# A change to a kernel

A Trainium2 kernel in raw Bass. Each change is traced through the code before it is run; then its result is given, and at the end why.

## The inputs

From the reference program:

~~~python
kernel_name = 'mk_conv_attn_hybrid_d2_conv_nchw256_r2_5fb6e2'
~~~

The reference program's inputs, by name, type and shape:

~~~text
x: float32 [8, 128, 32, 32]
L0_conv_bn_gamma: float32 [128]
L0_conv_bn_beta: float32 [128]
L0_conv_bn_mean: float32 [128]
L0_conv_bn_var: float32 [128]
L0_conv_dw_w: float32 [128]
L0_conv_pw_w: float32 [384, 128]
L0_conv_out_w: float32 [128, 128]
L0_conv_out_b: float32 [128]
L1_attn_w_qkv: float32 [384, 128]
L1_attn_w_proj: float32 [128, 128]
L1_attn_qn_w: float32 [2]
L1_attn_kn_w: float32 [2]
L1_ffn_Wr: float32 [128, 8]
L1_ffn_br: float32 [8]
L1_ffn_W1: float32 [8, 128, 128]
L1_ffn_b1: float32 [8, 128]
L1_ffn_g1: float32 [8, 128]
L1_ffn_be1: float32 [8, 128]
L1_ffn_m1: float32 [8, 128]
L1_ffn_v1: float32 [8, 128]
L1_ffn_W2: float32 [8, 128, 128]
L1_ffn_b2: float32 [8, 128]
L1_ffn_g2: float32 [8, 128]
L1_ffn_be2: float32 [8, 128]
L1_ffn_m2: float32 [8, 128]
L1_ffn_v2: float32 [8, 128]
L1_ffn_Wo: float32 [8, 128, 128]
L1_ffn_bo: float32 [8, 128]
~~~

## The kernel

This version passes the check below. Parts that the changes do not touch are left out, as marked.

~~~python
from contextlib import ExitStack
import concourse.bass as bass
from concourse import mybir
F32 = mybir.dt.float32
BF16 = mybir.dt.bfloat16
I32 = mybir.dt.int32
ACT = mybir.ActivationFunctionType
ALU = mybir.AluOpType
AX_X = mybir.AxisListType.X
ds = bass.ds
P = 128
B = 8
H = W = 32
T = H * W
HALF = T // 2
NT = T // P
NH0 = 4
D0 = P // NH0
NH1 = P // 2
NHB = B * NH1
NE = 8
HG = 4
NG = NHB // HG
BN_EPS0 = 1e-5
LN_EPS = 1e-5
RMS_EPS = 1e-6
BN_EPS = 1e-3
# ... lines 28 to 31 left out
INC = 16
QS = 256
STEPS = T // QS
SUB = 8
TURN = 2 * STEPS * SUB
GK = W
# ... lines 38 to 67 left out
HR = P // HG
# ... lines 69 to 92 left out
VC = HALF // NT
# ... lines 94 to 116 left out
PARAMS = ["L1_ffn_b1", "L1_ffn_g1", "L1_ffn_be1", "L1_ffn_m1", "L1_ffn_v1",
          "L1_ffn_b2", "L1_ffn_g2", "L1_ffn_be2", "L1_ffn_m2", "L1_ffn_v2"]
VECTORS = ["L0_conv_bn_gamma", "L0_conv_bn_beta", "L0_conv_bn_mean", "L0_conv_bn_var",
           "L0_conv_dw_w", "L0_conv_out_b"]
NPR = NE * len(PARAMS) + len(VECTORS)
def hybrid_kernel(nc, a, out):
    x_v = a["x"].rearrange("b c h w -> c b (h w)")
# ... lines 124 to 130 left out
    with ExitStack() as ctx:
        def sb(name, shape, dt=F32):
            return ctx.enter_context(nc.sbuf_tensor(name, shape, dt))
        def sem(name):
            return ctx.enter_context(nc.semaphore(name))
        X = sb("X", [P, B, T])
        WT = sb("WT", [P, 8 * P])
        ident = sb("ident", [P, P])
        mean_w = sb("mean_w", [P, P])
        causal = sb("causal", [P, P])
        PT = sb("PT", [P, NPR])
# ... lines 142 to 150 left out
        class Cut:
            def __init__(self, at=0):
                self.at = at
            def __call__(self, shape, dt=F32):
# ... lines 155 to 166 left out
                if len(shape) > 1:
                    ap = ap.rearrange("p (" + " ".join(names) + ") -> p " + " ".join(names),
                                      **dict(zip(names[1:], shape[1:])))
# ... lines 170 to 176 stand in the diff
        parts[0:2] = [cut([6, T], BF16) for _ in range(2)]
        rest0 = [cut([T]) for _ in range(2)]
        cut = Cut()
        E0 = [cut([NT, NH0, QS]) for _ in range(2)]
        K1, K2 = [[cut([NH0, T], BF16) for _ in range(2)] for _ in range(2)]
        Q1, Q2 = [[cut([NH0, HALF], BF16) for _ in range(2)] for _ in range(2)]
        V0 = [cut([T]) for _ in range(2)]
        RS = [cut([NH0, QS], BF16) for _ in range(2)]
        sums = cut([QS])
        rec = cut([QS])
        rec_rest = cut([QS])
        rec_parts = cut([3, QS], BF16)
        maxima = cut([2, NH0, GK], BF16)
        spread = cut([NT, P], BF16)
        window = cut([2 * GK - RB])
        identb = cut([P], BF16)
        cut = Cut()
        V1 = [cut([NT, VW])]
        Qs, Ks = [[cut([T], BF16) for _ in range(2)] for _ in range(2)]
# ... lines 196 to 219 left out
        cut = Cut(64 * 1024)
        xc0, sq0 = [cut([T]) for _ in range(2)]
        cut = Cut(80 * 1024)
# ... lines 223 to 225 left out
        cut = Cut(104 * 1024)
# ... lines 227 to 230 left out
        cut = Cut(in_p)
        wB = cut([NE, T])
        h1 = [cut([HALF]) for _ in range(2)]
        cut = Cut(in_h)
        bias_w, wT = [cut([T]) for _ in range(2)]
        cut = Cut()
        h2_first = [cut([HALF]) for _ in range(10)]
        cut = Cut(in_v)
        h2_first += [cut([HALF]) for _ in range(6)]
        cut = Cut(in_pl)
        pieces = [cut([KP, HALF]) for _ in range(PIECES // 2)]
        W2, Wo = [cut([NE, P]) for _ in range(2)]
        cut = Cut()
        pieces += [cut([KP, HALF]) for _ in range(PIECES // 2)]
        cut = Cut(in_c_late)
        h2w = [cut([HALF]) for _ in range(2)]
        res = [cut([HALF]) for _ in range(2)]
# ... lines 248 to 250 left out
        h2 = [cut([HALF]) for _ in range(2)]
        ps = ctx.enter_context(nc.psum_tensor("ps", [P, 8 * HALF], F32))
        def bank(k, n=1):
            return ps[:, k * HALF:(k + n) * HALF]
        c_scale0, c_bias0, c_wq, c_ck, c_t = 0, 1, 2, 4, 6
        c_A1, c_B1, c_A2, c_B2, c_sd = 8, 16, 24, 32, 40
        def cv(c, n=1):
            return CV[:, c:c + n]
        def param(name):
            if name in PARAMS:
                k = NE * PARAMS.index(name)
                return PT[:, k:k + NE]
            k = NE * len(PARAMS) + VECTORS.index(name)
            return PT[:, k:k + 1]
        def wt(what):
            k, n = {"q0": (0, P), "k0": (P, P), "v0": (2 * P, P), "out": (3 * P, P),
# ... lines 267 to 273 stand in the diff
        a_bn, a_mm, a_hi, a_rest, a_lo = [sem(n) for n in ("a_bn", "a_mm", "a_hi", "a_rest", "a_lo")]
        a_stored = [sem(f"a_stored_{k}") for k in range(3)]
        k_loaded = [sem("k_loaded_even"), sem("k_loaded_odd")]
        raw_k_loaded = [sem("raw_k_loaded_even"), sem("raw_k_loaded_odd")]
        raw_q_loaded = [sem("raw_q_loaded_low"), sem("raw_q_loaded_high")]
# ... lines 279 to 281 left out
        b_raw, b_max, b_moved, b_guard = [sem(n) for n in ("b_raw_scores", "b_max", "b_max_turned", "b_guard")]
# ... lines 283 to 304 left out
        f_gate = sem("f_gate_stored")
        f_wb = [sem(f"f_wb_loaded_{e}") for e in range(NE)]
        f_biased = sem("f_biased")
# ... lines 308 to 314 stand in the diff
        RS_LOADS = 3 * NH0
        NSTEP = B * STEPS
        C_STORES = 13
        E_LOADS = 4
        MASKS = [sum(j == t for j, t in units) for units in QUADS]
        D_LOADS = 2 * HG
        def wait(eng, s, v):
            if isinstance(v, int) and v <= 0:
                return
            eng.wait_ge(s, v)
        def turns(eng, body, drained):
            for i in range(B // 2):
                body(i, range(TURN))
            for k in range(TAIL + 1):
                body(B // 2, range(k, k + 1))
                drained(k)
        def in_range(i, k, lag):
            if not isinstance(i, int):
                return True
            return 0 <= i * TURN + k - lag < B // 2 * TURN
        def raw_bank(K):
            return 4 * (K % 2) if K < RAMP else 0
        def wait_moved(eng, i, st):
            if isinstance(i, int) and i * 2 * STEPS + st < 0:
                return
            eng.wait_ge(rs_loaded[st % 2], i * (STEPS * RS_LOADS * INC) + (st // 2 + 1) * (RS_LOADS * INC))
        class Steps:
            def __init__(self, s, names):
                self.s, self.names = s, names
            def after(self, eng, i, name):
                wait(eng, self.s, i * len(self.names) + self.names.index(name) + 1)
# ... lines 346 to 376 left out
        def half(ap, th):
            return ap[:, th * HALF:(th + 1) * HALF]
        def flat(ap):
            return ap.rearrange("p n t -> p (n t)")
        def rows(dram, n, r, k):
            return dram[r:r + k, n, :, :, :].rearrange("r a h t -> (a h) r t")
# ... lines 383 to 399 stand in the diff
                sp.wait_ge(a_lo, b * 2 + 2)
                sp.dma_start(parts0[b].rearrange("k p t -> p k t"), parts[b % 3]).then_inc(a_stored[b % 3], INC)
            def load_k_part(b, par, tile, r, kind, loaded):
                src = parts0[ds(b, 1), kind].rearrange("o (n i) t -> i (o n) t", n=NH0)
                sp.dma_start(tile[par][D0 * r:D0 * (r + 1), :, :], src).then_inc(loaded[par], INC)
            def load_raw_k(b, par):
                for r, tile in enumerate((K1, K2)):
                    load_k_part(b, par, tile, r, 3, raw_k_loaded)
            def load_rest_k(b, par):
                for tile, r, kind in ((K1, 1, 4), (K1, 2, 3), (K2, 0, 5), (K2, 2, 4)):
# ... lines 410 to 413 left out
            def load_q_part(b, th, tile, r, kind, loaded):
                src = parts0[ds(b, 1), kind, :, th * HALF:(th + 1) * HALF].rearrange("o (n i) t -> i (o n) t", n=NH0)
                sp.dma_start(tile[th][D0 * r:D0 * (r + 1), :, :], src).then_inc(loaded[th], INC)
            def load_raw_q(b, th):
                for r in range(2):
                    load_q_part(b, th, Q1, r, 0, raw_q_loaded)
# ... lines 420 to 427 left out
            def feed(i, last=False):
                for st in range(2 * STEPS):
                    g = i * (2 * STEPS) + st
                    par, q = st // STEPS, st % STEPS
                    b, sub = i * 2 + par, i * TURN + par * (TURN // 2)
                    if not (last and par == 1) and q == 1:
                        sp.wait_ge(b_qk, sub * 2 + 2 * SUB * (STEPS // 2))
                        load_q(b + 1, 0)
                    for r, part_made in enumerate((b_rhi, b_rmid, b_rlo)):
                        sp.wait_ge(part_made, g + 1)
                        for n in range(NH0):
                            sp.dma_start(RS[st % 2][GK * r:GK * (r + 1), n, :], rec_parts[GK * n:GK * (n + 1), r, :])\
                                .then_inc(rs_loaded[st % 2], INC)
                    if not (last and par == 1) and q == 2:
                        sp.wait_ge(b_qk, sub * 2 + TURN)
                        load_q(b + 1, 1)
                    first_image = isinstance(i, int) and i == 0 and par == 0
                    if q == 0 and not first_image and not (last and par == 1):
                        sp.wait_ge(b_qk, sub * 2)
                        load_k(b + 1, 1 - par)
                        sp.wait_ge(b_pv, sub)
                        load_v(b + 1, 1 - par)
            for b in range(5):
                store_parts(b)
            sp.wait_ge(a_stored[0], INC)
            load_raw_k(0, 0)
            for th in range(2):
                load_raw_q(0, th)
            load_rest_k(0, 0)
            for th in range(2):
                load_rest_q(0, th)
            for b in range(5, B):
                store_parts(b)
            for k in range(3):
                sp.wait_ge(a_stored[k], len(range(k, B, 3)) * INC)
            load_k(1, 1)
            for i in range(B // 2):
                feed(i, last=i == B // 2 - 1)
            def store_stacks(n):
                for d in range(2):
                    q, k, r = hi_plane(d), hi_plane(2 + d), 6 * d
                    sp.dma_start(rows(qstack, n, r, 3), planes[:, q:q + 1, :].to_broadcast([P, 3, HALF]))\
                        .then_inc(c_stored, INC)
                    sp.dma_start(rows(qstack, n, r + 3, 2), planes[:, q + 1:q + 2, :].to_broadcast([P, 2, HALF]))\
# ... lines 472 to 503 left out
            for what, first, count in (("hi", 0, 3), ("mid", 3, 2)):
                for d in range(2):
                    C0A.after(sp, 0, f"{what}{d}")
                    plane = hi_plane(d) + (what == "mid")
                    sp.dma_start(rows(qstack, 0, 6 * d + first, count),
                                 planes0[:, plane:plane + 1, :].to_broadcast([P, count, HALF])).then_inc(c_stored, INC)
# ... lines 510 to 575 left out
        def _(pool):
# ... lines 577 to 616 left out
            def pool_b(i, only=None):
                for par in range(2) if only is None else [only]:
# ... lines 619 to 622 left out
                    else:
                        wait(pool, rs_loaded[1], i * (RS_LOADS * INC))
# ... lines 625 to 629 left out
            def pool_c0():
                def squares(k):
                    C0A.after(pool, 0, f"s{2 * k + 1}")
                    pool.tensor_tensor(xn0_h[k], xn0_h[k], spare0, ALU.add).then_inc(c0_pool, 1)
# ... lines 634 to 660 left out
            def pool_root(steps, n, p, t_sem, first, v, y, t):
                first()
                for j in (1, 2, 3):
# ... lines 664 to 669 left out
                    pool.tensor_scalar(t, t, -0.5, 1.5, ALU.mult, ALU.add).then_inc(t_sem, 1)
# ... lines 671 to 674 left out
            def pool_c(n):
# ... lines 676 to 681 left out
                for j, last in enumerate(("ssq", "ssk")):
# ... lines 683 to 687 left out
                    pool.tensor_tensor(xn_h[j], xn_h[j], scratch[j], ALU.add).then_inc(c_pool, 1)
# ... lines 689 to 691 left out
                for k, to in enumerate((spare, xn_h[1])):
                    pool.tensor_tensor(to, nrm[k], nrm[2 + k], ALU.mult).then_inc(c_pool, 1)
                CG.after(pool, m, "p1")
                pool.tensor_tensor(spare, spare, xn_h[1], ALU.add).then_inc(c_pool, 1)
# ... lines 696 to 706 left out
                    pool_c(n + 1)
                if n:
                    pool_e(n - 1)
# ... lines 710 to 723 stand in the diff
            act.activation(wt("out"), w[:, 3 * P:4 * P], ACT.Copy).then_inc(w_copied, 1)
# ... lines 725 to 732 stand in the diff
                for k in range(2):
                    act.wait_ge(a_mm, b * 3 + k + 1)
                    act.activation(parts[par][:, 3 * k, :], bank(2 * k, 2), ACT.Copy).then_inc(a_hi, 1)
# ... lines 736 to 742 left out
            def act_b(i, subs):
                for k in subs:
                    K = i * TURN + k
                    if k % SUB == L_OUT % SUB and in_range(i, k, L_OUT):
                        g0 = (k - L_OUT) // SUB
                        act.wait_ge(b_pv, i * TURN + (g0 + 1) * SUB)
                        act.activation(Yall[:, ds(i * 2 + g0 // STEPS, 1), (g0 % STEPS) * QS:(g0 % STEPS + 1) * QS]
                                       .rearrange("p o t -> p (o t)"), bank(6)[:, 0:QS], ACT.Copy).then_inc(b_out, 1)
                    if k % NH0 == 0 and in_range(i, k, L_MOVE):
                        c = (k - L_MOVE) % TURN
                        q = c // SUB % STEPS
                        at = (q % 2) * QS + c // NH0 % 2 * P
                        act.wait_ge(b_moved, i * (TURN // NH0) + k // NH0)
# ... lines 756 to 758 left out
                    if k % SUB == 2 and in_range(i, k, L_SUM + SUB):
                        g = i * (2 * STEPS) + (k - L_SUM - SUB) // SUB
                        act.wait_ge(b_sum, g * SUB + SUB)
                        wait(act, b_rec, g)
                        act.activation(sums, bank(7)[:, 0:QS], ACT.Copy).then_inc(b_summed, 1)
                    if k % SUB == 3 and in_range(i, k, L_SUM + SUB + 1):
                        st = (k - L_SUM - SUB - 1) // SUB
                        act.wait_ge(b_rec, i * (2 * STEPS) + st + 1)
# ... lines 767 to 772 left out
                    if in_range(i, k, L_EXP):
# ... lines 774 to 777 left out
                        for hp in range(2):
                            act.wait_ge(b_qk, K * 2 + (hp + 1 - 2 * L_EXP))
                            wait(act, b_pv, K + (1 - L_EXP - 2 * SUB))
                            act.activation(E0[c // SUB % 2][:, c % SUB, 2 * hp:2 * hp + 2, :].rearrange("p n q -> p (n q)"),
                                           bank(2 + hp), ACT.Exp, scale=SCALE0).then_inc(b_exp, 1)
            def act_c0(k):
# ... lines 784 to 800 left out
                elif k == 9:
                    for j in range(2):
                        C0D.after(act, 0, f"v{'qk'[j]}")
                        act.activation(xn0_h[j], xn0_h[j], ACT.Sqrt).then_inc(c0_act, 1)
                    C0P.after(act, 0, "va")
                    act.activation(dev0, variances(bank(2), 0, NT), ACT.Sqrt, bias=eps_c[:, 0:1]).then_inc(c0_act, 1)
                elif k == 12:
                    for j, to in enumerate((spare0, sq0_h[0])):
                        C0D.after(act, 0, f"n{j}")
                        act.activation(to, nrm0[j], ACT.Abs, scale=cv(c_ck + j)).then_inc(c0_act, 1)
# ... lines 811 to 836 left out
            for f in range(NG * NC):
                act.wait_ge(d_qk, f + 1)
                wait(act, d_pv, (BPC * f + BPC - 1 - RING) // HG + 1)
                at = f % PRING * CW
                act.activation(PR1[:, at:at + CW], bank(BPC * (f % 2), BPC), ACT.Exp).then_inc(d_exp, 1)
            def relu1(p, k):
# ... lines 843 to 849 left out
                wait(act, g_h2, n - 1)
                act.activation(h1[k % 2], x, ACT.Relu, bias=cv(c_B1 + e), scale=cv(c_A1 + e)).then_inc(g_r1, 1)
            def relu2(p, k, to):
                n, e = p * (2 * NE) + k, k % NE
                act.wait_ge(g_h2, n + 1)
                act.activation(to, bank(2 + k % 2), ACT.Relu, bias=cv(c_B2 + e), scale=cv(c_A2 + e)).then_inc(g_r2, 1)
# ... lines 856 to 868 left out
                    if n - 1 >= 2 * NE + 2:
                        act.wait_ge(g_w, n - 2)
                    relu2((n - 1) // (2 * NE), k, h2[k % 2])
# ... lines 872 to 882 stand in the diff
                    b = i * 2 + par
                    pe.wait_ge(a_bn, b + 1)
                    for k, w in enumerate(("q0", "k0")):
                        wait(pe, a_rest, b * 2 + (k - 1))
                        for th in range(2):
                            mm = pe.matmul(bank(2 * k + th), wt(w), half(xbn[par], th), start=True, stop=True)
                        mm.then_inc(a_mm, 1)
                    wait(pe, a_hi, b * 5 - 2)
                    for t in range(NT):
                        mm = pe.matmul(bank(4, 2)[:, t * P:(t + 1) * P], xbn[par][:, t * P:(t + 1) * P], wt("v0"),
                                       start=True, stop=True)
                    mm.then_inc(a_mm, 1)
            for i in range(B // 2):
                pe_a(i)
            pe.wait_ge(a_hi, B * 5 - 2)
            pe.wait_ge(a_rest, B * 2)
            pe.wait_ge(b_const, 14)
            def sums_of(i, k, K):
                if in_range(i, k, L_SUM):
                    c = (k - L_SUM) % TURN
                    kb, sl = c % SUB, c // SUB % 2
                    if kb == 0:
                        wait(pe, b_summed, i * (2 * STEPS) + (k - L_SUM) // SUB)
                    pe.wait_ge(b_exp, K * 2 + (2 - 2 * L_SUM))
                    for n in range(NH0):
                        mm = pe.matmul(bank(7)[GK * n:GK * (n + 1), 0:QS],
                                       window[:, GK - RB - RB * kb:2 * GK - RB - RB * kb], E0[sl][:, kb, n, :],
                                       start=kb == 0, stop=kb == SUB - 1, skip_group_check=True)
                    mm.then_inc(b_sum, 1)
            def pe_b(i, subs):
                for k in subs:
                    K = i * TURN + k
                    if k % NH0 == 0 and in_range(i, k, L_MOVE):
                        pe.wait_ge(b_max, K)
                        wait(pe, b_guard, i * (TURN // NH0) + (k // NH0 - 1))
                        wait(pe, b_exp, K * 2 + (-1 - 2 * L_EXP))
                        for n in range(NH0):
                            mm = pe.matmul(bank(2)[3 * GK:P, n * P:(n + 1) * P],
                                           maxima[:, (k - L_MOVE) // NH0 % 2, n, :], identb, start=True, stop=True)
                        mm.then_inc(b_moved, 1)
                    if in_range(i, k, 0):
                        par, q, qb = k // (TURN // 2), k // SUB % STEPS, k // NH0 % 2
                        n, th = k % NH0 // 2 * 2, k % 2
                        if k % (TURN // 2) == 0:
                            pe.wait_ge(raw_k_loaded[par], i * (RAW_LOADS * INC) + RAW_LOADS * INC)
                        if q % 2 == 0 and k % SUB == 0:
                            pe.wait_ge(raw_q_loaded[q // 2], (i * 2 + (par + 1)) * (RAW_LOADS * INC))
                        wait(pe, b_max, K - 1 if K < RAMP else K)
                        at = (q % 2) * QS + qb * P
                        for r, keys in enumerate((K1, K2)):
                            mm = pe.matmul(bank(raw_bank(K) + r), Q1[q // 2][D0 * r:D0 * (r + 1), n + r, at:at + P],
                                           half(keys[par][D0 * r:D0 * (r + 1), n + r, :], th), start=True, stop=True)
                        mm.then_inc(b_raw, 1)
                    if k % NH0 == 0:
                        sums_of(i, k, K)
                    for hp in range(2):
                        if in_range(i, k, L_EXP):
                            c = (k - L_EXP) % TURN
                            par, q, kb = c // (TURN // 2), c // SUB % STEPS, c % SUB
                            at = (q % 2) * QS
                            if k % NH0 == 0 and hp == 0 and in_range(i, k, L_MOVE):
                                wait(pe, b_guard, i * (TURN // NH0) + k // NH0)
                            if kb == 0 and hp == 0:
                                pe.wait_ge(b_guard, (i * (TURN // SUB) + ((k - L_EXP) // SUB + 1)) * (SUB // NH0))
                            if c % (TURN // 2) == 0 and hp == 0:
                                pe.wait_ge(k_loaded[par], ((K - L_EXP) // TURN + 1) * (K_LOADS * INC))
                            if c % (2 * SUB) == 0 and hp == 0:
                                pe.wait_ge(q_loaded[q // 2], ((K - L_EXP) // (TURN // 2) + 1) * (Q_LOADS * INC))
                            wait(pe, b_exp, K * 2 + (hp - 1 - 2 * L_EXP))
                            for n in (2 * hp, 2 * hp + 1):
                                o = bank(2 + hp)[:, (n % 2) * QS:(n % 2 + 1) * QS]
                                pe.matmul(o, K1[par][0:3 * D0, n, kb * P:(kb + 1) * P],
                                          Q1[q // 2][0:3 * D0, n, at:at + QS], start=True, stop=False)
                                mm = pe.matmul(o, K2[par][:, n, kb * P:(kb + 1) * P],
                                               Q2[q // 2][:, n, at:at + QS], start=False, stop=True)
                            mm.then_inc(b_qk, 1)
                        if in_range(i, k, L_NORM):
# ... lines 960 to 962 left out
                            wait(pe, b_norm, K * 2 + (hp - 1 - 2 * L_NORM))
# ... lines 964 to 968 left out
                    if in_range(i, k, L_PV):
                        c = (k - L_PV) % TURN
                        par, kb, sl = c // (TURN // 2), c % SUB, c // SUB % 2
                        if c % (TURN // 2) == 0:
                            wait(pe, v_loaded[par], (i + (k - L_PV) // TURN) * INC)
                        if kb == 0:
                            wait(pe, b_out, i * (2 * STEPS) + (k - L_PV) // SUB)
                        pe.wait_ge(b_norm, K * 2 + (2 - 2 * L_PV))
                        for n in range(NH0):
                            v = kb * P + D0 * n
                            mm = pe.matmul(bank(6)[D0 * n:D0 * (n + 1), 0:QS], V0[par][:, v:v + D0], E0[sl][:, kb, n, :],
                                           start=kb == 0, stop=kb == SUB - 1, skip_group_check=True)
                        mm.then_inc(b_pv, 1)
            def columns(ap, th):
                return ap[:, th * HALF:(th + 1) * HALF]
            def variance(squares, blocks, o, t_sem):
                for t in blocks:
                    mm = pe.matmul(o[:, t * VC:(t + 1) * VC], squares[:, t * P:(t + 1) * P], mean_w[:, 0:VC],
                                   start=True, stop=True)
                mm.then_inc(t_sem, 1)
            def variance_by_head(squares, o, t_sem):
                for th in range(2):
                    mm = pe.matmul(o[NH1 * th:NH1 * (th + 1), :], mean_w[:, 0:NH1], columns(squares, th),
                                   start=True, stop=True)
                mm.then_inc(t_sem, 1)
            def project(n, th, o, t_sem):
                pe.matmul(o, wt("out"), columns(Yall[:, n, :], th), start=True, stop=True).then_inc(t_sem, 1)
            def mean_of(n, th, o, t_sem):
                pe.matmul(o, mean_w[:, :], columns(X[:, n, :], th), start=True, stop=True).then_inc(t_sem, 1)
            def queries_keys(centred, k, o, t_sem):
                for th in range(2):
                    mm = pe.matmul(o[NH1 * th:NH1 * (th + 1), :], wt("qk1")[:, NH1 * k:NH1 * (k + 1)],
                                   columns(centred, th),
                                   start=True, stop=True)
                mm.then_inc(t_sem, 1)
            def values_of(centred, th, o, t_sem):
                for t in range(NT // 2):
                    at = th * HALF + t * P
                    mm = pe.matmul(o[:, t * P:(t + 1) * P], centred[:, at:at + P], wt("v1"), start=True, stop=True)
                mm.then_inc(t_sem, 1)
            def pe_c0(k):
                if k == 1:
                    pe.wait_ge(b_max, SUB * NSTEP)
# ... lines 1012 to 1062 left out
            def pe_e(n, name, o):
# ... lines 1064 to 1079 left out
                elif n + 1 < B:
                    ED.after(pe, n, "Y1")
                    for half_at in range(2):
                        mm = pe.matmul(o[GK * half_at:GK * (half_at + 1), :], Wr[:, :], columns(Yall[:, n, :], half_at),
                                       start=True, stop=True)
                    mm.then_inc(e_pe, 1)
                else:
# ... lines 1087 to 1092 left out
                    for t in range(NT):
                        mm = pe.matmul(o[:, t * NE:(t + 1) * NE], Yall[:, n, t * P:(t + 1) * P], Wr[:, 0:NE],
# ... lines 1095 to 1102 left out
            def scores1(f):
# ... lines 1104 to 1110 left out
                for r in range(max(len(runs(QUADS[q])) for _, q, _ in banks)):
                    for k, q, h in banks:
                        if r < len(runs(QUADS[q])):
                            s, j, t, n = runs(QUADS[q])[r]
                            mm = pe.matmul(bank(at + k)[:, s * P:(s + n) * P],
# ... lines 1116 to 1133 left out
            def values1(g, q):
# ... lines 1135 to 1148 left out
                for s, j, t, k in runs(QUADS[q]):
                    high = t >= NT // 2
                    o = bank(6 + g % 2)[:, (t - high * NT // 2) * P:(t + k - high * NT // 2) * P]
                    for h in range(HG):
                        v = VE * (gi * HG + h) + (0 if high else VE // 2)
                        m = min(HR, VW - v) if g < 2 else VE
                        mm = pe.matmul(o[HR * h:HR * h + m, :], V1[n % 2][:, j, v:v + m],
# ... lines 1156 to 1198 left out
            def first(p, k):
                wait(pe, g_r1, p * (2 * NE) + k - 1)
                pe.matmul(bank(k % 2), W1[:, k % NE, :], half(Yall[:, ORDER[p], :], k // NE), start=True, stop=True)\
                    .then_inc(g_h1, 1)
            def second(p, k):
                n = p * (2 * NE) + k
                pe.wait_ge(g_r1, n + 1)
                wait(pe, g_r2, n - 1)
# ... lines 1207 to 1213 left out
            for name in TAIL_ORDER:
# ... lines 1215 to 1220 left out
                elif name == "tr":
                    pe.wait_ge(f_dve, 6)
                    for t in range(NT):
                        mm = pe.transpose(bank(6, 2)[0:NE, t * P:(t + 1) * P], lw[:, t, :], ident[:, :])
                    mm.then_inc(f_mm, 1)
                elif name == "bias":
                    pe.wait_ge(f_dve, 7)
                    for th in range(2):
                        mm = pe.matmul(bank(4 + th), bo[:, :], wT[0:NE, th * HALF:(th + 1) * HALF], start=True, stop=True)
                    mm.then_inc(f_mm, 1)
# ... lines 1231 to 1251 left out
                third(B - 1, k - 2)
            second(B - 1, 2 * NE - 1)
            third(B - 1, 2 * NE - 2)
# ... lines 1255 to 1275 stand in the diff
            chain(dve.tensor_tensor(cv(c_t), param("L0_conv_bn_mean"), cv(c_scale0), ALU.mult))
            chain(dve.tensor_tensor(cv(c_bias0), cv(c_bias0), cv(c_t), ALU.subtract))
            def normalized(b):
# ... lines 1279 to 1289 stand in the diff
                    dve.wait_ge(a_hi, b * 5 + (k + 1))
# ... lines 1291 to 1296 stand in the diff
            def dve_b(i, subs):
                for k in subs:
                    K = i * TURN + k
                    if in_range(i, k, 0):
                        dve.wait_ge(b_raw, K + 1)
                        wait(dve, b_moved, i * (TURN // NH0) + (k // NH0 - 1))
                        n, y = k % NH0 // 2 * 2, k % 2 * (H // 2)
                        dve.reduce_max(maxima[:, k // NH0 % 2, n:n + 2, y:y + H // 2],
                                       bank(raw_bank(K), 2).rearrange("p (n y x) -> p n y x", n=2, x=GK), AX_X).then_inc(b_max, 1)
                    if in_range(i, k, L_NORM):
                        c = (k - L_NORM) % TURN
                        for hp in range(2):
                            e = E0[c // SUB % 2][:, c % SUB, 2 * hp:2 * hp + 2, :].rearrange("p n q -> p (n q)")
                            dve.wait_ge(b_spread, K * 2 + (hp + 1 - 2 * L_NORM))
                            dve.tensor_tensor(e, e, bank(4 + hp), ALU.mult).then_inc(b_norm, 1)
                    if k % SUB == 2 and in_range(i, k, L_SUM + SUB):
                        g = i * (2 * STEPS) + (k - L_SUM - SUB) // SUB
                        dve.wait_ge(b_summed, g + 1)
                        wait(dve, b_rrest, g)
                        dve.reciprocal(rec, sums).then_inc(b_rec, 1)
                    if k % SUB == 3 and in_range(i, k, L_SUM + SUB + 1):
                        g = i * (2 * STEPS) + (k - L_SUM - SUB - 1) // SUB
                        dve.wait_ge(b_rhi, g + 1)
                        wait(dve, b_rlo, g)
# ... lines 1321 to 1323 left out
            def residual(n, th, o, t_sem):
                x = columns(X[:, n, :], th)
                dve.scalar_tensor_tensor(x, o, param("L0_conv_out_b"), x, ALU.add, ALU.add).then_inc(t_sem, 1)
            def dve_c0(k):
# ... lines 1328 to 1331 left out
                elif k == 3:
                    for th in range(2):
                        C0P.after(dve, 0, f"m{th}")
                        dve.tensor_tensor(xc0_h[th], columns(X[:, 0, :], th), bank(th), ALU.subtract).then_inc(c0_dve, 1)
                elif k == 6:
                    C0P.after(dve, 0, "vb")
                    dve.tensor_scalar(nrm0[4], bank(0), LN_EPS, RMS_EPS, ALU.add, ALU.mult).then_inc(c0_dve, 1)
                elif k == 9:
                    C0D.after(dve, 0, "eb")
                    for j in range(2):
                        C0G.after(dve, 0, f"ss{j}")
                        dve.scalar_tensor_tensor(xn0_h[j], xn0_h[j], 0.5, nrm0[4], ALU.mult, ALU.add).then_inc(c0_dve, 1)
                elif k == 11:
                    for j in range(2):
                        C0A.after(dve, 0, f"rsd{j}")
                        dve.reciprocal(xn0_h[j], xn0_h[j]).then_inc(c0_dve, 1)
# ... lines 1348 to 1355 left out
                elif k == 13:
                    C0D.after(dve, 0, "p1")
                    dve.tensor_tensor(xn0_h[0], xn0_h[0], xn0_h[1], ALU.add).then_inc(c0_dve, 1)
                    C0A.after(dve, 0, "ab1")
                    dve.tensor_tensor(spare0, spare0, sq0_h[0], ALU.add).then_inc(c0_dve, 1)
                    C0D.after(dve, 0, "bound")
                    dve.scalar_tensor_tensor(nrm0[4], xn0_h[0], GUARD, spare0, ALU.add, ALU.min).then_inc(c0_dve, 1)
# ... lines 1363 to 1368 left out
                elif k == 15:
                    C0A.after(dve, 0, "sd")
                    dve.reciprocal(dev0, dev0).then_inc(c0_dve, 1)
# ... lines 1372 to 1376 left out
            def root_first(steps, n, name, t_sem, v, y):
                steps.after(dve, n, name)
                dve.tensor_scalar(y.bitcast(I32), v.bitcast(I32), -0.5, MAGIC, ALU.mult, ALU.add).then_inc(t_sem, 1)
            def root_round(steps, n, p, j, t_sem, v, y, t):
# ... lines 1381 to 1385 left out
                dve.scalar_tensor_tensor(y, t, 1.5, y, ALU.add, ALU.mult).then_inc(t_sem, 1)
# ... lines 1387 to 1653 left out
~~~

## The check

Each version is built for the chip and then run in the instruction-level simulator with its race detector on. The run must end, and the outputs must be finite and agree with the reference within bounds. A version can fail by a data race, a semaphore race, a deadlock, NaN or inf, wrong values, a read of memory that it has not written, or a refusal by the build. The simulator fills memory that was never written with NaN and refuses most reads of bytes that still belong to an earlier tile.

## Change 1, to the kernel above

~~~diff
--- before.py
+++ after.py
@@ -170,7 +170,7 @@
                 return ap
         cut = Cut()
         WR = cut([8, P])
-        PRr = cut([P])
+        PRr, PRv = [cut([P]) for _ in range(2)]
         xbn = [cut([T]) for _ in range(2)]
         parts = [None, None, cut([6, T], BF16)]
         cut = Cut(NT * NH0 * QS * 4)
@@ -267,7 +267,8 @@
                     "qk1": (4 * P, 2 * P), "v1": (6 * P, P), "proj": (7 * P, P)}[what]
             return WT[:, k:k + n]
         w_loaded, ffn_w_loaded = sem("w_loaded"), sem("ffn_w_loaded")
-        x_loaded_first, x_loaded_rest = sem("x_loaded_first"), sem("x_loaded_rest")
+        x_loaded = [sem(f"x_loaded_{k}") for k in range(3)]
+        vectors_loaded, params_loaded, rows_loaded = [sem(n) for n in ("vectors_loaded", "params_loaded", "rows_loaded")]
         ident_set, eps_set = sem("ident_set"), sem("eps_set")
         w_turned, w_copied = sem("w_turned"), sem("w_copied")
         param_step, param_sd = sem("param_step"), sem("param_sd")
@@ -308,7 +309,7 @@
         g_h1, g_r1, g_h2, g_r2 = [sem(n) for n in ("g_h1", "g_relu1", "g_h2", "g_relu2")]
         g_w, g_y3, g_res = [sem(n) for n in ("g_weighted", "g_third", "g_res")]
         out_stored = [sem("out_stored_low"), sem("out_stored_high")]
-        W_LOADS = 4 + len(PARAMS) + len(VECTORS) + 3
+        NFP = NE * len(PARAMS)
         FFN_LOADS = 4
         K_LOADS, Q_LOADS, RAW_LOADS = 4, 4, 2
         RAMP = 12
@@ -383,17 +384,18 @@
         block = ctx.enter_context(nc.Block())
         @block.sync
         def _(sp):
-            sp.dma_start(X[:, 0:2, :], x_v[:, 0:2, :]).then_inc(x_loaded_first, INC)
+            sp.dma_start(X[:, 0, :], x_v[:, 0, :]).then_inc(x_loaded[0], INC)
             sp.dma_start(WR[:, 0:3, :], a["L0_conv_pw_w"].rearrange("(k p) c -> p k c", p=P)).then_inc(w_loaded, INC)
             sp.dma_start(WR[:, 3, :], a["L0_conv_out_w"]).then_inc(w_loaded, INC)
             sp.dma_start(WR[:, 4:7, :], a["L1_attn_w_qkv"].rearrange("(k p) c -> p k c", p=P)).then_inc(w_loaded, INC)
             sp.dma_start(WR[:, 7, :], a["L1_attn_w_proj"]).then_inc(w_loaded, INC)
+            sp.dma_start(X[:, 1, :], x_v[:, 1, :]).then_inc(x_loaded[1], INC)
+            sp.dma_start(X[:, 2:B, :], x_v[:, 2:B, :]).then_inc(x_loaded[2], INC)
             for k, name in enumerate(["L1_attn_qn_w", "L1_attn_kn_w"]):
                 sp.dma_start(qkw[:, 2 * k:2 * k + 2],
-                             a[name].rearrange("(o c) -> o c", o=1).to_broadcast([P, 2])).then_inc(w_loaded, INC)
+                             a[name].rearrange("(o c) -> o c", o=1).to_broadcast([P, 2])).then_inc(rows_loaded, INC)
             sp.dma_start(br_b[:, :],
-                         a["L1_ffn_br"].rearrange("(o c) -> o c", o=1).to_broadcast([P, NE])).then_inc(w_loaded, INC)
-            sp.dma_start(X[:, 2:B, :], x_v[:, 2:B, :]).then_inc(x_loaded_rest, INC)
+                         a["L1_ffn_br"].rearrange("(o c) -> o c", o=1).to_broadcast([P, NE])).then_inc(rows_loaded, INC)
             sp.dma_start(Wr[:, 0:NE], a["L1_ffn_Wr"]).then_inc(ffn_w_loaded, INC)
             sp.dma_start(bo[:, :], a["L1_ffn_bo"]).then_inc(ffn_w_loaded, INC)
             def store_parts(b):
@@ -710,14 +712,15 @@
             pool_e(B - 1)
         @block.scalar
         def _(act):
+            for k, name in enumerate(VECTORS):
+                act.dma_start(PRv[k:k + 1, :], a[name].rearrange("(o c) -> o c", o=1)).then_inc(vectors_loaded, INC)
             for k, name in enumerate(PARAMS):
-                act.dma_start(PRr[NE * k:NE * (k + 1), :], a[name]).then_inc(w_loaded, INC)
-            for k, name in enumerate(VECTORS):
-                r = NE * len(PARAMS) + k
-                act.dma_start(PRr[r:r + 1, :], a[name].rearrange("(o c) -> o c", o=1)).then_inc(w_loaded, INC)
+                act.dma_start(PRr[NE * k:NE * (k + 1), :], a[name]).then_inc(params_loaded, INC)
             act.wait_ge(eps_set, 4)
             act.activation(eps_c[:, 4:5], eps_c[:, 2:3], ACT.Sqrt)
-            act.wait_ge(w_turned, 1)
+            act.wait_ge(param_step, 2)
+            act.activation(cv(c_sd + 2 * NE), cv(c_sd + 2 * NE), ACT.Sqrt).then_inc(param_sd, 1)
+            act.wait_ge(w_turned, 2)
             w = bank(0, 2)
             act.activation(WT[:, 0:3 * P].rearrange("p (s n i) -> p n s i", s=3, n=NH0),
                            w[:, 0:3 * P].rearrange("p (n s i) -> p n s i", s=3, n=NH0), ACT.Copy).then_inc(w_copied, 1)
@@ -725,8 +728,8 @@
             act.activation(wt("qk1").rearrange("p (s d h) -> p s h d", s=2, d=2),
                            w[:, 4 * P:6 * P].rearrange("p (s h d) -> p s h d", s=2, d=2), ACT.Copy).then_inc(w_copied, 1)
             act.activation(WT[:, 6 * P:8 * P], w[:, 6 * P:8 * P], ACT.Copy).then_inc(w_copied, 1)
-            act.wait_ge(param_step, 3)
-            act.activation(cv(c_sd, 17), cv(c_sd, 17), ACT.Sqrt).then_inc(param_sd, 1)
+            act.wait_ge(param_step, 11)
+            act.activation(cv(c_sd, 2 * NE), cv(c_sd, 2 * NE), ACT.Sqrt).then_inc(param_sd, 1)
             for b in range(B):
                 par = b % 3
                 wait(act, a_stored[par], b // 3 * INC)
@@ -872,11 +875,15 @@
         @block.tensor
         def _(pe):
             pe.wait_ge(ident_set, 4)
-            pe.wait_ge(w_loaded, W_LOADS * INC)
+            pe.wait_ge(vectors_loaded, len(VECTORS) * INC)
+            pe.transpose(bank(7)[:, 0:len(VECTORS)], PRv[0:len(VECTORS), :], ident[0:len(VECTORS), 0:len(VECTORS)])\
+                .then_inc(w_turned, 1)
+            pe.wait_ge(w_loaded, 4 * INC)
             for k in range(8):
                 mm = pe.transpose(ps[:, k * P:(k + 1) * P], WR[:, k, :], ident[:, :])
             mm.then_inc(w_turned, 1)
-            pe.transpose(bank(2)[:, 0:NPR], PRr[0:NPR, :], ident[0:NPR, 0:NPR]).then_inc(w_turned, 1)
+            pe.wait_ge(params_loaded, len(PARAMS) * INC)
+            pe.transpose(bank(6)[:, 0:NFP], PRr[0:NFP, :], ident[0:NFP, 0:NFP]).then_inc(w_turned, 1)
             pe.wait_ge(w_copied, 4)
             def pe_a(i):
                 for par in range(2):
@@ -1255,21 +1262,16 @@
             third(B - 1, 2 * NE - 1)
         @block.vector
         def _(dve):
-            dve.wait_ge(w_turned, 2)
-            dve.tensor_copy(PT[:, :], bank(2)[:, 0:NPR]).then_inc(param_step, 1)
-            dve.wait_ge(param_step, 1)
-            dve.tensor_scalar(cv(c_sd, NE), param("L1_ffn_v1"), BN_EPS, None, ALU.add).then_inc(param_step, 1)
-            dve.tensor_scalar(cv(c_sd + NE, NE), param("L1_ffn_v2"), BN_EPS, None, ALU.add)
-            dve.tensor_scalar(cv(c_sd + 2 * NE), param("L0_conv_bn_var"), BN_EPS0, None, ALU.add)\
-                .then_inc(param_step, 1)
-            step = [3]
+            step = [0]
             def chain(ins):
                 step[0] += 1
                 ins.then_inc(param_step, 1)
                 dve.wait_ge(param_step, step[0])
+            dve.wait_ge(w_turned, 1)
+            chain(dve.tensor_copy(PT[:, NFP:NPR], bank(7)[:, 0:len(VECTORS)]))
+            chain(dve.tensor_scalar(cv(c_sd + 2 * NE), param("L0_conv_bn_var"), BN_EPS0, None, ALU.add))
             dve.wait_ge(param_sd, 1)
-            dve.wait_ge(param_step, 3)
-            chain(dve.reciprocal(cv(c_sd, 17), cv(c_sd, 17)))
+            chain(dve.reciprocal(cv(c_sd + 2 * NE), cv(c_sd + 2 * NE)))
             chain(dve.tensor_tensor(cv(c_scale0), param("L0_conv_bn_gamma"), cv(c_sd + 2 * NE), ALU.mult))
             chain(dve.tensor_tensor(cv(c_scale0), cv(c_scale0), param("L0_conv_dw_w"), ALU.mult))
             chain(dve.tensor_tensor(cv(c_bias0), param("L0_conv_bn_beta"), param("L0_conv_dw_w"), ALU.mult))
@@ -1279,11 +1281,15 @@
                 wait(dve, a_mm, b * 3 - 3)
                 dve.tensor_scalar(xbn[b % 2], X[:, b, :], cv(c_scale0), cv(c_bias0),
                                   ALU.mult, ALU.add).then_inc(a_bn, 1)
-            dve.wait_ge(x_loaded_first, INC)
+            dve.wait_ge(x_loaded[0], INC)
             normalized(0)
+            dve.wait_ge(w_turned, 3)
+            chain(dve.tensor_copy(PT[:, 0:NFP], bank(6)[:, 0:NFP]))
+            dve.tensor_scalar(cv(c_sd, NE), param("L1_ffn_v1"), BN_EPS, None, ALU.add)
+            chain(dve.tensor_scalar(cv(c_sd + NE, NE), param("L1_ffn_v2"), BN_EPS, None, ALU.add))
             for b in range(B):
-                if b + 1 == 2:
-                    dve.wait_ge(x_loaded_rest, INC)
+                if b + 1 in (1, 2):
+                    dve.wait_ge(x_loaded[b + 1], INC)
                 if b + 1 < B:
                     normalized(b + 1)
                 for k in range(2):
@@ -1291,6 +1297,9 @@
                     wait(dve, a_lo, b * 2 + (k - 1))
                     dve.tensor_tensor(rest0[k], bank(2 * k, 2), parts[b % 3][:, 3 * k, :],
                                       ALU.subtract).then_inc(a_rest, 1)
+            dve.wait_ge(param_sd, 2)
+            chain(dve.reciprocal(cv(c_sd, 2 * NE), cv(c_sd, 2 * NE)))
+            dve.wait_ge(rows_loaded, 3 * INC)
             chain(dve.tensor_scalar(cv(c_wq, 2), qkw[:, 0:2], SCALE1, None, ALU.mult))
             chain(dve.scalar_tensor_tensor(cv(c_ck, 2), qkw[:, 2:4], -1.0, qkw[:, 2:4], ALU.mult, ALU.max))
             chain(dve.tensor_scalar(cv(c_ck, 2), cv(c_ck, 2), 2.0 ** 0.5, None, ALU.mult))
~~~

### Trace

1. The diff, in order.
 - Scratch: `PRv` ([P] fp32) is added beside `PRr`; `xbn` and `parts[2]` move up.
 - Semaphores: `x_loaded[0..2]`, `vectors_loaded`, `params_loaded` and `rows_loaded` replace `x_loaded_first`, `x_loaded_rest` and part of `w_loaded`.
 - Constants: `W_LOADS` goes, `NFP = NE * len(PARAMS)` comes.
 - Sync queue: `X` is loaded in three pieces; `qkw` and `br_b` count on `rows_loaded`.
 - Scalar: vectors load into `PRv`, params into `PRr`; one early Sqrt of column `c_sd + 16`; `w_turned` 2; later `param_step` 11 and a Sqrt of 16 columns.
 - Tensor: a transpose of `PRv` to bank 7, eight weight transposes to banks 0 and 1, a transpose of `PRr` to bank 6.
 - Vector: `step` starts at 0, the vector chain runs first, the params part follows `normalized(0)`, and their reciprocal follows the image loop.

2. Space. `WR` is 8*128*4 = 4096 bytes, `PRr` and `PRv` 512 each, `xbn` 2*4096 = 8192, `parts[2]` 6*1024*2 = 12288. The sum is 25600. The next `Cut` starts at 8*4*256*4 = 32768. Does the shift reach another live tile? It ends 7168 bytes short, so it stays inside the bytes that `E0[0]` later covers, as before.

3. New loads. `PRv[k:k + 1, :]` is written for k = 0 to 5, six DMAs of 16 each. The tensor engine waits for `len(VECTORS) * INC` = 96 and reads `PRv[0:6, :]`. `PRr` rows 8k to 8k+7 for k = 0 to 9 give 80 rows, and the wait is 160; `NFP` = 80. Both waits ask for the full total of their semaphore, the value at which the Trainium skill's "DMA: Bandwidth & Descriptors" says that all data has landed. `w_loaded` gets four increments in the printed lines, wait 64. `rows_loaded` gets 2 + 1 = 3 loads, wait 48. These counts match.

4. PSUM. Bank 7 takes 6 columns and is read after `w_turned` 1; bank 6 takes 80 columns and is read after `w_turned` 3. Weight transposes fill banks 0 and 1, read by Scalar after `w_turned` 2. Could Vector's copy of bank 7 meet a tensor write in that bank? The next tensor writes go to banks 0, 1, 6, then 0 to 5 in `pe_a`. Banks 6 and 7 are used again in `pe_b`, behind `pe.wait_ge(a_rest, B * 2)` = 16, and those increments follow both copies in Vector's program. Separate banks close it.

5. `X` pieces. `normalized(0)` follows `x_loaded[0]` at 16. In the loop, b = 0 waits `x_loaded[1]` before `normalized(1)`, b = 1 waits `x_loaded[2]` before `normalized(2)`; images 3 to 7 are in that same third DMA. At b = 7 neither condition holds. Covered.

6. Vector's first chain, counting `param_step`:
 - copy `PT[:, NFP:NPR]`: 1
 - `c_sd + 2 * NE` from the variance: 2
 Scalar waits 2, takes the Sqrt, `param_sd` = 1. Vector resumes:
 - reciprocal: 3
 - gamma times sd: 4
 - times `L0_conv_dw_w`: 5
 - beta times `L0_conv_dw_w`: 6
 - the printed `cv(c_t)` product: 7
 - `cv(c_bias0)` minus `cv(c_t)`: 8
 The early Sqrt is therefore ordered on both sides, with only column 56 touched.

7. The part after `normalized(0)`. `chain(dve.tensor_copy(PT[:, 0:NFP], bank(6)[:, 0:NFP]))` makes 9. `dve.tensor_scalar(cv(c_sd, NE), param("L1_ffn_v1"), ...)` carries no `then_inc`. `chain(dve.tensor_scalar(cv(c_sd + NE, NE), ...))` makes 10. `normalized` increments `a_bn`, not `param_step`. So the value stands at 10 on entry to the image loop.

8. Scalar waits `act.wait_ge(param_step, 11)` before its second Sqrt. Can an eleventh increment come from elsewhere? The next printed chained instruction is the reciprocal after the loop, behind `dve.wait_ge(param_sd, 2)`. `param_sd` reaches 2 only by the Sqrt that waits for 11. Could a left-out line increment `param_step`? The earlier program counted exactly three Vector increments (copy, v1, variance), set `step = [3]`, and waited on successive values; another contributor that could land ahead of those waits, uncounted in `step`, would have broken the order they give. Nothing printed supplies one.

9. Does the loop itself advance meanwhile? At b = 0 Vector issues `normalized(1)`, whose wait on `a_mm` is `b * 3 - 3` = 0 and is skipped, then waits `dve.wait_ge(a_hi, 1)`. `a_hi` is incremented by Scalar in its image loop, which stands after the wait for 11. Vector stops there with `param_step` = 10.

10. The tensor engine. `w_copied` reaches 4, since the copies stand before Scalar's wait. Image 0 goes through: `a_rest` waits -1 and 0 are skipped, `a_hi` wait -2 is skipped, and `a_mm` reaches 3. At b = 1, k = 0 it waits `a_rest` >= 1, which Vector owes. The Sync queue waits in `store_parts` on `a_lo`, produced later still. Every party is held by Scalar.

11. Other places, briefly. The plain v1 `tensor_scalar` has its own columns 40 to 47 and the chained one 48 to 55, so they do not overlap. Their reader, the second Sqrt, is never reached. Left-out lines that might name the removed semaphores cannot be judged.

12. Weighing: space, loads, banks and the early chain close. The count of 10 against a wait for 11 is fixed by program text, holds on every schedule, and blocks the second Sqrt with `a_hi` still at 0. No race was found on the way there. The forecast is a hang, met in the first image of the first phase.

Verdict before the run: it deadlocks (chance of passing: 3 in 100).

### Result

The version deadlocked.

~~~text
DeadlockException: Deadlock detected!
simulate(): machine quiescent with 66 timeline(s) still parked — deadlock:
  core 0 I-11294: parked on SemWait { wait: SyncWait { sync_type: semaphore, id: 117, ant_name: Some("a_rest"), wait_mode: sem_ge_imm, wait_value: Some(1), wait_reg: None }, receive_overhead_ns: 29 }
  core 0 I-3062: parked on SemWait { wait: SyncWait { sync_type: semaphore, id: 116, ant_name: Some("a_hi"), wait_mode: sem_ge_imm, wait_value: Some(4), wait_reg: None }, receive_overhead_ns: 35 }
[cut]
~~~

## Trying a fix

Steps 7 and 8 found it: `param_step` stops at 10 under a wait for 11. The wait for `a_rest` 1 fits step 10's tensor engine; `a_hi` 4 matches no printed wait, so likely a left-out one. The message is cut. Counting the v1 instruction supplies the eleventh increment.

~~~diff
--- before.py
+++ after.py
@@ -1286,5 +1286,5 @@
             dve.wait_ge(w_turned, 3)
             chain(dve.tensor_copy(PT[:, 0:NFP], bank(6)[:, 0:NFP]))
-            dve.tensor_scalar(cv(c_sd, NE), param("L1_ffn_v1"), BN_EPS, None, ALU.add)
+            chain(dve.tensor_scalar(cv(c_sd, NE), param("L1_ffn_v1"), BN_EPS, None, ALU.add))
             chain(dve.tensor_scalar(cv(c_sd + NE, NE), param("L1_ffn_v2"), BN_EPS, None, ALU.add))
             for b in range(B):
~~~

The copy makes 9, v1 10 and v2 11, so Scalar's Sqrt runs with both column groups counted, and `param_sd` 2 frees the later reciprocal. The next increment follows that Sqrt, so the wait is not raced. Later chained values shift by one, but `chain` takes them from `step[0]`. The risks are a left-out fixed wait on `param_step` and a fault in the image loop that the hang hid; both seem small. Chance of passing: 87 in 100.

The patched version passed the check.

The run confirms that, with the v1 add counted, Scalar gets its eleventh increment and the image loop completes; the patched version was not run on a chip. It cures the fault and gives up no part of the change, though `chain` also makes the v2 add wait for the v1 add, which different columns do not need. That a left-out line holds the `a_hi` waiter remains an inference.

## Why change 1 failed

The rule is code arithmetic: a wait for a count cannot pass if fewer increments can come before it without depending on it. Before the change the literal matched: the copy, the v1 add and the variance add made 3, and Scalar waited for 3 in front of its only Sqrt counted on `param_sd`. A chip would hang as well; the Trainium skill's "Debugging Trainium Hangs" names unsatisfiable semaphore waits as a cause.

The trace in hindsight. Steps 7 to 9 decided it, and step 10 derived the tensor engine's wait before the message showed one that fits it. Step 8's exclusion of a hidden contributor was inference from the earlier count of three, over left-out lines; the deadlock, and the pass with one more increment, support it. The `a_hi` waiter was not named in the trace. The patched version keeps the layout, the separate loads and the transposes to banks 6 and 7, so its pass agrees with the closings in steps 2 to 5, although no run tested them alone. No second fault showed.

To carry over. When a change moves, adds or removes semaphore increments, or changes the count of a wait, recount the increments that can occur before each wait on that semaphore, leaving out instructions without `then_inc` and any increment that itself depends on that wait.
